# A change to a kernel

A Trainium2 kernel in raw Bass. Each change is traced through the code before it is run; then its result is given, and at the end why.

## The inputs

From the reference program:

~~~python
kernel_name = 'mk_flamingo_gated_d1_seqx_r2_c07e27'
~~~

The reference program's inputs, by name, type and shape:

~~~text
x: float32 [32, 100, 512]
ctx_1024: float32 [32, 722, 512]
g_xattn: float32 [1]
g_ffn: float32 [1]
L0_xattn_wq: float32 [512, 512]
L0_xattn_bq: float32 [512]
L0_xattn_wk: float32 [512, 512]
L0_xattn_bk: float32 [512]
L0_xattn_wv: float32 [512, 512]
L0_xattn_bv: float32 [512]
L0_xattn_wo: float32 [512, 512]
L0_xattn_bo: float32 [512]
L0_ffn_g_info: float32 [12, 2, 512]
L0_ffn_W_qkv: float32 [512, 1536]
L0_ffn_W_proj: float32 [512, 512]
L0_ffn_b_proj: float32 [512]
~~~

## The kernel

This version passes the check below. Parts that the changes do not touch are left out, as marked.

~~~python
from contextlib import ExitStack
import numpy as np
import concourse.bass as bass
# ... lines 4 to 9 stand in the diff
P = 128
B, S, D = 32, 100, 512
C = 722
H, HD = 16, 32
KT = D // P
HPT = P // HD
REG = 5
ROWS = B * S
# ... lines 18 to 24 stand in the diff
    def done(self, instruction):
        instruction.then_inc(self.sem, 1)
        self.n += 1
    def wait(self, engine, back=0):
        engine.wait_ge(self.sem, self.base + (self.n - back))
class Memory:
    def __init__(self, nc, ctx, prefix):
        self.nc, self.ctx, self.prefix = nc, ctx, prefix
    def sb(self, name, shape, dt=F32):
        return self.ctx.enter_context(self.nc.sbuf_tensor(self.prefix + name, shape, dt))
    def ps(self, name, shape):
        return self.ctx.enter_context(self.nc.psum_tensor(self.prefix + name, shape, F32))
    def sem(self, name):
        return self.ctx.enter_context(self.nc.semaphore(self.prefix + name))
def f32(ap):
    return ap.bitcast(F32)
def repeated(ap, dim, times):
    shape = list(ap.shape)
    shape[dim] = times
    return ap.broadcast_to(shape)
def row_of(vector, partitions):
    return repeated(vector.rearrange("(a n) -> a n", a=1), 0, partitions)
def three_products(pe, out, left_hi, left_lo, right_hi, right_lo, first, last):
    pe.matmul(out, left_hi, right_hi, start=first, stop=False)
    pe.matmul(out, left_hi, right_lo, start=False, stop=False)
    return pe.matmul(out, left_lo, right_hi, start=False, stop=last)
GB = 4
GROUPS = B // GB
GS = GB * S
def stage_queries(nc, x, wq, bq, ident_dram, q_parts):
    with ExitStack() as ctx:
        m = Memory(nc, ctx, "q_")
        ident = m.sb("ident", [P, P])
        w_raw = m.sb("w_raw", [P, KT, D])
        w_hi, w_lo = m.sb("w_hi", [P, KT, D], F32R), m.sb("w_lo", [P, KT, D], F32R)
        bias = m.sb("bias", [P, KT])
        eps = m.sb("eps", [P, 1])
        rows = m.sb("rows", [S, GB, D])
# ... lines 63 to 67 left out
        bank = [m.ps(f"bank{i}", [P, 512]) for i in range(8)]
        turned, product = bank[:4], bank[4:]
        loaded, w_split, rows_in = m.sem("loaded"), m.sem("w_split"), m.sem("rows_in")
# ... lines 71 to 75 left out
        q_hi_ready, q_lo_ready, stored = m.sem("q_hi_ready"), m.sem("q_lo_ready"), m.sem("stored")
        block = ctx.enter_context(nc.Block())
        x_groups = x.rearrange("(g r) s d -> g s r d", r=GB)
        @block.sync
        def _(sp):
            sp.dma_start(rows[:], x_groups[0]).then_inc(rows_in, 16)
            sp.dma_start(w_raw[:], wq.rearrange("(k p) n -> p k n", p=P)).then_inc(loaded, 16)
            sp.dma_start(bias[:], bq.rearrange("(k p) -> p k", p=P), allow_slow_non_contiguous=True).then_inc(loaded, 16)
            sp.dma_start(ident[:], ident_dram).then_inc(loaded, 16)
            def store(g):
                sp.wait_ge(q_hi_ready, g * KT + KT)
                sp.wait_ge(q_lo_ready, g * KT + KT)
                for part, t in enumerate((q_hi, q_lo)):
                    dst = q_parts[part].rearrange("(k p) n -> p k n", p=P)
                    sp.dma_start(dst[:, :, bass.ds(g * GS, GS)], f32(t[:])).then_inc(stored, 16)
            with sp.Fori(0, GROUPS - 1) as g:
                sp.wait_ge(normed_ready, g + 1)
                sp.dma_start(rows[:], x_groups[g + 1]).then_inc(rows_in, 16)
                store(g)
            store(GROUPS - 1)
            sp.wait_ge(stored, 32 * GROUPS)
        @block.vector
        def _(dve):
            dve.memset(eps[:], EPS).then_inc(eps_set, 1)
            dve.wait_ge(loaded, 48)
            dve.wait_ge(w_split, 1)
            dve.tensor_tensor(w_lo[:], w_raw[:], w_hi[:], ALU.subtract).then_inc(w_split, 1)
            STEPS = GB + GB + 1
            def normalise(g):
# ... lines 105 to 108 left out
                step.wait(dve)
# ... lines 110 to 114 left out
                step.wait(dve)
                for r in range(GB):
                    last = dve.tensor_scalar(normed[:, r, :], rows[:, r, :], moments[:, r, 0:1],
                                             rstd[:, r:r + 1], ALU.subtract, ALU.mult)
                last.then_inc(normed_ready, 1)
            def split_rows(g):
                for k in range(KT):
                    dve.wait_ge(xt_hi_ready, g * KT + k + 1)
                    dve.tensor_tensor(xt_lo[:, k, :], turned[k][:, 0:GS], xt_hi[:, k, :],
                                      ALU.subtract).then_inc(xt_lo_ready, 1)
            def split_queries(g):
                for k in range(KT):
                    dve.wait_ge(q_hi_ready, g * KT + k + 1)
                    dve.scalar_tensor_tensor(q_lo[:, k, :], product[k][:, 0:GS], bias[:, k:k + 1],
                                             q_hi[:, k, :], ALU.add, ALU.subtract).then_inc(q_lo_ready, 1)
# ... lines 130 to 137 left out
        def _(act):
            act.wait_ge(loaded, 48)
            act.activation(w_hi[:], w_raw[:], ACT.Copy).then_inc(w_split, 1)
            act.wait_ge(eps_set, 1)
            def roots(g):
                act.wait_ge(dve_step, g * (2 * GB + 1) + 2 * GB)
                act.activation(std[:], moments[:, :, 1], ACT.Sqrt, bias=eps[0:S, :]).then_inc(act_std, 1)
            def split_rows(g):
                for k in range(KT):
                    act.wait_ge(turned_ready, g * KT + k + 1)
                    act.activation(xt_hi[:, k, :], turned[k][:, 0:GS], ACT.Copy).then_inc(xt_hi_ready, 1)
            def split_queries(g, stores_before):
                for k in range(KT):
                    act.wait_ge(product_ready, g * KT + k + 1)
                    if k == 0 and stores_before:
                        act.wait_ge(stored, g * 32)
                    act.activation(q_hi[:, k, :], product[k][:, 0:GS], ACT.Identity,
                                   bias=bias[:, k:k + 1]).then_inc(q_hi_ready, 1)
# ... lines 156 to 166 left out
        def _(pe):
            pe.wait_ge(loaded, 48)
            def turn(g):
                pe.wait_ge(normed_ready, g + 1)
                for k in range(KT):
                    for r in range(GB):
                        last = pe.transpose(turned[k][:, r * S:(r + 1) * S],
                                            normed[:, r, k * P:(k + 1) * P], ident[0:S, 0:S])
                    last.then_inc(turned_ready, 1)
            def project(g):
                pe.wait_ge(xt_lo_ready, g * KT + KT)
                for n in range(KT):
                    for k in range(KT):
                        cols = slice(n * P, (n + 1) * P)
                        last = three_products(pe, product[n][:, 0:GS], w_hi[:, k, cols], w_lo[:, k, cols],
                                              xt_hi[:, k, :], xt_lo[:, k, :], k == 0, k == KT - 1)
                    last.then_inc(product_ready, 1)
            turn(0)
            pe.wait_ge(w_split, 2)
            project(0)
            turn(1)
            with pe.Fori(1, GROUPS - 1) as g:
                pe.wait_ge(q_lo_ready, g * KT)
                project(g)
                turn(g + 1)
            pe.wait_ge(q_lo_ready, (GROUPS - 1) * KT)
            project(GROUPS - 1)
CT = -(-C // P)
CPAD = CT * P
C_LAST = C - (CT - 1) * P
HALF = (C // 2 + 1) // 2 * 2
HALVES = (slice(0, HALF), slice(HALF, C))
MAX_HALVES = (slice(0, HALF), slice(C - HALF, C))
STACK = 3 * HD
SROWS = STACK + HPT
VW = 2 * HD + 2
HG = 2
# ... lines 204 to 240 left out
def work_use(kind, index, b):
    if kind == "values":
        return index, A_FIRST + b * A_USES + index
    at = index if kind == "turn" else CT + index
    return (at, at) if b is None else (CT + at, A_FIRST + b * A_USES + CT + at)
def stage_cross(nc, context, wk, bk, wv, ident_dram, neg_ident_dram, q_parts, mix_parts, prob_sums):
    with ExitStack() as ctx:
        m = Memory(nc, ctx, "c_")
        ident = m.sb("ident", [P, P])
        neg_ident = m.sb("neg_ident", [HPT, HPT])
        rows = m.sb("rows", [P, CT, D])
# ... lines 252 to 261 left out
        prob = [m.sb(f"prob{i}", [P, CT, S]) for i in range(2)]
# ... lines 263 to 267 left out
        mix = [m.ps(f"mix{i}", [P, 512]) for i in range(2)]
        shift_bank = mix[0][:, HG * 2 * S:HG * 2 * S + S]
        consts_in, w_hi_done, w_lo_done = m.sem("consts_in"), m.sem("w_hi_done"), m.sem("w_lo_done")
        w_in = [m.sem(f"w_in{n}") for n in range(2)]
# ... lines 272 to 277 left out
        shift_full, shift_done = m.sem("shift_full"), m.sem("shift_done")
        scores_full, exp_hi_done, exp_done = m.sem("scores_full"), m.sem("exp_hi_done"), m.sem("exp_done")
        p_lo_done, mix_done = m.sem("p_lo_done"), m.sem("mix_done")
        mixed_done, stored = m.sem("mixed_done"), m.sem("stored")
        block = ctx.enter_context(nc.Block())
# ... lines 283 to 290 left out
        def _(sp):
# ... lines 292 to 331 left out
        def _(pool):
            fills = [(k_stack[:, :, C:CPAD], 0.0), (k_stack[STACK:SROWS, :, 0:C], 1.0),
                     (v[:, CT - 1, :, :], 0.0), (v[0:C_LAST, CT - 1, :, 2 * HD:2 * HD + 1], 1.0),
                     (v[:, 0:CT - 1, :, 2 * HD + 1:VW], 0.0), (v[:, 0:CT - 1, :, 2 * HD:2 * HD + 1], 1.0)]
            for n, (part, value) in enumerate(fills):
                if n:
                    pool.wait_ge(cleared, n)
                pool.memset(f32(part), value).then_inc(cleared, 1)
# ... lines 340 to 552 left out
def stage_rows(nc, x, mix_parts, prob_sums, inverses, bv, g_xattn, wo, bo, g_info, w_qkv, ident_dram, x1_dram, qkv_dram, sim_dram):
    with ExitStack() as ctx:
        m = Memory(nc, ctx, "r_")
        ident = m.sb("ident", [P, P])
        raw = [m.sb(f"raw{i}", [P, KT, D]) for i in range(4)]
        w_hi = [m.sb(f"w_hi{i}", [P, KT, D], F32R) for i in range(4)]
        w_lo = [m.sb(f"w_lo{i}", [P, KT, D], F32R) for i in range(4)]
        gate, gate_bias = m.sb("gate", [P, 1]), m.sb("gate_bias", [P, D])
# ... lines 561 to 565 left out
        sums = m.sb("sums", [P, H * ROWS // P])
# ... lines 567 to 569 left out
        x1, normed = m.sb("x1", [P, D]), m.sb("normed", [P, D])
        nt_hi, nt_lo = m.sb("nt_hi", [P, KT, P], F32R), m.sb("nt_lo", [P, KT, P], F32R)
        stats, moments, std, rstd = m.sb("stats", [P, 6]), m.sb("moments", [P, 2]), m.sb("std", [P, 1]), m.sb("rstd", [P, 1])
        qkv = m.sb("qkv", [P, 3, D])
# ... lines 574 to 576 left out
        sim = m.sb("sim", [P, 1])
        turned_x, mixed = m.ps("turned_x", [P, KT, P]), m.ps("mixed", [P, D])
        product = [m.ps(f"product{i}", [P, D]) for i in range(3)]
        consts_in, w_hi_done, w_lo_done = m.sem("consts_in"), m.sem("w_hi_done"), m.sem("w_lo_done")
        w_in = [m.sem(f"w_in{i}") for i in range(4)]
        sums_in, sums_done, inv_stored = m.sem("sums_in"), m.sem("sums_done"), m.sem("inv_stored")
        set_up, act_setup, stats_seen = m.sem("set_up"), m.sem("act_setup"), m.sem("stats_seen")
# ... lines 584 to 591 left out
        block = ctx.enter_context(nc.Block())
        @block.sync
        def _(sp):
# ... lines 595 to 650 left out
        def _(pool):
            pool.wait_ge(consts_in, 80)
            def join_attn(t, follows):
                step = Tally(a_step, t * A_STEPS)
                pool.wait_ge(a_in, (t + 1) * 16 * A_LOADS)
                if follows:
                    pool.wait_ge(a_hi, t)
                    pool.wait_ge(a_lo, t)
                step.done(pool.tensor_tensor(attn[:], parts[:, 0, :, :], parts[:, 1, :, :], ALU.add))
                step.wait(pool)
                pool.tensor_tensor(attn[:], attn[:], parts[:, 2, :, :], ALU.mult).then_inc(a_joined, 1)
                pool.wait_ge(a_joined, t + 1)
                step.done(pool.tensor_tensor(attn[:], attn[:], repeated(value_bias[:].unsqueeze(2), 2, P), ALU.add))
            join_attn(0, False)
            with pool.Fori(1, TILES) as t:
                join_attn(t, True)
        @block.scalar
        def _(act):
# ... lines 669 to 680 left out
            def root(t):
                act.wait_ge(x1_step, t * X1_STEPS + X1_STEPS - 1)
                act.activation(std[:], moments[:, 1:2], ACT.Sqrt, bias=eps[:]).then_inc(act_std, 1)
            def split_normed(t):
                act.wait_ge(n_turned, t + 1)
                act.activation(nt_hi[:], turned_x[:], ACT.Copy).then_inc(n_hi, 1)
            def queries(t, stored_before):
                act.wait_ge(q_full, t + 1)
                if stored_before:
                    act.wait_ge(q_stored, 16 * t)
                    act.wait_ge(sim_ready, t)
                act.activation(q_sq[:], product[0][:], ACT.Square).then_inc(q_sq_done, 1)
                act.activation(qkv[:, 0, :], product[0][:], ACT.Copy).then_inc(q_out, 1)
            def keys_values(t, stored_before):
                if stored_before:
                    act.wait_ge(kv_stored, 16 * t)
                for n in (1, 2):
                    act.wait_ge(kv_full, 2 * t + n)
                    act.activation(qkv[:, n, :], product[n][:], ACT.Copy).then_inc(kv_out, 1)
# ... lines 700 to 702 left out
            def body(t, stored_before, more_attn=True):
                split_normed(t)
                root(t + 1)
                queries(t, stored_before)
                query_root(t)
                keys_values(t, stored_before)
                if more_attn:
                    split_attn(t + 2)
# ... lines 711 to 722 left out
        def _(dve):
            dve.wait_ge(sums_in, 16)
            dve.reciprocal(sums[:], sums[:]).then_inc(sums_done, 1)
            for n in range(4):
                dve.wait_ge(w_hi_done, n + 1)
                dve.tensor_tensor(w_lo[n][:], raw[n][:], w_hi[n][:], ALU.subtract).then_inc(w_lo_done, 1)
            dve.wait_ge(consts_in, 80)
            by_head = guide[:].rearrange("p (h d) -> p h d", d=HD)
            step = Tally(set_up)
            step.done(dve.memset(eps[:], EPS))
            dve.tensor_tensor(guide_sq[:], guide[:], guide[:], ALU.mult).then_inc(sim_step, 1)
# ... lines 734 to 736 left out
            dve.wait_ge(act_setup, 2)
            step.done(dve.reciprocal(guide_norm[:, 2, :], guide_norm[:, 1, :]))
            step.wait(dve)
            step.done(dve.tensor_tensor(by_head, by_head, repeated(guide_norm[:, 2, :].unsqueeze(2), 2, HD), ALU.mult))
            step.done(dve.tensor_scalar(gate_bias[:], gate_bias[:], gate[:], None, ALU.mult))
            step.wait(dve)
            def split_attn(t):
                dve.wait_ge(a_hi, t + 1)
                dve.tensor_tensor(at_lo[:], attn[:], at_hi[:], ALU.subtract).then_inc(a_lo, 1)
            def residual(t, stored_before):
# ... lines 747 to 752 left out
                step.wait(dve)
                dve.tensor_tensor(x1[:], x1[:], gate_bias[:], ALU.add).then_inc(x1_ready, 1)
                dve.wait_ge(x1_ready, t + 1)
                step.done(dve.bn_stats(stats[:], x1[:]))
                step.wait(dve)
# ... lines 758 to 761 left out
                step.wait(dve)
# ... lines 763 to 766 left out
            def split_normed(t):
                dve.wait_ge(n_hi, t + 1)
                dve.tensor_tensor(nt_lo[:], turned_x[:], nt_hi[:], ALU.subtract).then_inc(n_lo, 1)
            def query_sums(t):
# ... lines 771 to 775 left out
                step.wait(dve)
                step.done(dve.tensor_reduce(dot_sum[:], q_dot[:].rearrange("p (h d) -> p h d", d=HD), AX.X, ALU.add))
                return step
            def similarity(t, step, stored_before):
                dve.wait_ge(q_root, t + 1)
                step.done(dve.reciprocal(q_norm[:, 1, :], q_norm[:, 0, :]))
                step.wait(dve)
                step.done(dve.tensor_tensor(cosine[:], dot_sum[:], q_norm[:, 1, :], ALU.mult))
                step.wait(dve)
                step.done(dve.tensor_scalar(cosine[:], cosine[:], 1.0 / H, None, ALU.mult))
                step.wait(dve)
                if stored_before:
                    dve.wait_ge(sim_stored, 16 * t)
                dve.tensor_reduce(sim[:], cosine[:], AX.X, ALU.add).then_inc(sim_ready, 1)
            def body(t, more_attn=True):
                split_normed(t)
                residual(t + 1, True)
                similarity(t, query_sums(t), True)
                if more_attn:
                    split_attn(t + 2)
# ... lines 796 to 802 left out
            with dve.Fori(1, TILES - 2) as t:
                body(t)
            body(TILES - 2, False)
            split_normed(TILES - 1)
            similarity(TILES - 1, query_sums(TILES - 1), True)
        @block.tensor
        def _(pe):
            pe.wait_ge(consts_in, 80)
            def mix_attn(t):
                pe.wait_ge(a_lo, t + 1)
                for k in range(KT):
                    last = three_products(pe, mixed[:], at_hi[:, k, :], at_lo[:, k, :], w_hi[0][:, k, :],
                                          w_lo[0][:, k, :], k == 0, k == KT - 1)
                last.then_inc(a_mixed, 1)
            def turn_normed(t):
                pe.wait_ge(normed_ready, t + 1)
                for k in range(KT):
                    last = pe.transpose(turned_x[:, k, :], normed[:, k * P:(k + 1) * P], ident[:])
                last.then_inc(n_turned, 1)
            def project(n):
                for k in range(KT):
                    last = three_products(pe, product[n][:], nt_hi[:, k, :], nt_lo[:, k, :], w_hi[n + 1][:, k, :],
                                          w_lo[n + 1][:, k, :], k == 0, k == KT - 1)
                last.then_inc(q_full if n == 0 else kv_full, 1)
            def project_all(t, follows):
                pe.wait_ge(n_lo, t + 1)
                if follows:
                    pe.wait_ge(q_out, t)
                project(0)
                if follows:
                    pe.wait_ge(kv_out, 2 * t)
                project(1)
                project(2)
            def body(t, follows):
                turn_normed(t)
                mix_attn(t + 1)
                project_all(t, follows)
            pe.wait_ge(w_lo_done, 1)
            mix_attn(0)
            pe.wait_ge(w_lo_done, 4)
            body(0, False)
            with pe.Fori(1, TILES - 1) as t:
                body(t, True)
# ... lines 846 to 852 stand in the diff
        raw = m.sb("raw", [P, KT, D])
# ... lines 854 to 873 stand in the diff
        y = m.sb("y", [S, D])
# ... lines 875 to 976 stand in the diff
            dve.wait_ge(sim_in, 16)
            step.done(dve.memset(ones[:], 1.0))
            step.done(dve.tensor_reduce(ends[:, 0:1], sim[:, REG:S], AX.X, ALU.min))
            step.done(dve.tensor_reduce(ends[:, 1:2], sim[:, REG:S], AX.X, ALU.max))
            dve.wait_ge(ends_turned, 1)
            step.done(dve.tensor_reduce(low_high[:, 0:1], mix_bank[0:1, 0:B], AX.X, ALU.min))
            step.done(dve.tensor_reduce(low_high[:, 1:2], mix_bank[0:1, B:2 * B], AX.X, ALU.max))
            dve.wait_ge(ends_turned, 2)
# ... lines 985 to 1130 stand in the diff
                    last = pe.matmul(turned[0][:, k * S:(k + 1) * S], mixed[:, k * P:(k + 1) * P], fold[:],
                                     start=True, stop=True)
                last.then_inc(o_turned, 1)
# ... lines 1134 to 1163 stand in the diff
    mix_parts = nc.dram_tensor("mix_parts", [2, D, ROWS], F32).ap()
    prob_sums = nc.dram_tensor("prob_sums", [H, ROWS], F32).ap()
    inverses = nc.dram_tensor("inverses", [H, ROWS], F32).ap()
# ... lines 1167 to 1178 stand in the diff
def kernel(**inputs):
    import concourse.bacc as bacc
    from concourse.bass_utils import run_bass_kernel_spmd
    fold = np.zeros((QR, S), np.float32)
    for q in range(S):
        fold[q, q] = 0.5 if q < REG else 1.0
    for q in range(REG):
        fold[S + q, q] = 0.5
    arrays = {name: np.ascontiguousarray(inputs[name]) for name in INPUTS}
    arrays |= {"ident": np.eye(P, dtype=np.float32), "neg_ident": -np.eye(HPT, dtype=np.float32),
               "fold": fold}
    nc = bacc.Bacc("TRN2", target_bir_lowering=False, num_devices=1)
    args = [nc.dram_tensor(f"in_{name}", a.shape, mybir.dt.from_np(a.dtype), kind="ExternalInput").ap()
            for name, a in arrays.items()]
    out = nc.dram_tensor("out", (B, S, D), F32, kind="ExternalOutput").ap()
    flamingo_block(nc, *args, out)
    result = run_bass_kernel_spmd(nc, [{f"in_{name}": a for name, a in arrays.items()}], core_ids=[0])
    return result.results[0]["out"]
~~~

## The check

Each version is built for the chip and then run in the instruction-level simulator with its race detector on. The run must end, and the outputs must be finite and agree with the reference within bounds. A version can fail by a data race, a semaphore race, a deadlock, NaN or inf, wrong values, a read of memory that it has not written, or a refusal by the build. The simulator fills memory that was never written with NaN and refuses most reads of bytes that still belong to an earlier tile.

## Change 1, to the kernel above

~~~diff
--- before.py
+++ after.py
@@ -4,6 +4,7 @@
 from concourse import mybir
 F32 = mybir.dt.float32
 F32R = mybir.dt.float32r
+BF16 = mybir.dt.bfloat16
 ALU = mybir.AluOpType
 ACT = mybir.ActivationFunctionType
 AX = mybir.AxisListType
@@ -18,7 +19,7 @@
 EPS = 1e-5
 LOGIT_SCALE = HD ** -0.5
 THRESHOLD = 0.9
-MASKED = -1e30
+MASKED = 2.0 ** 100
 class Tally:
     def __init__(self, sem, base=0):
         self.sem, self.base, self.n = sem, base, 0
@@ -846,7 +847,8 @@
             turn_normed(TILES - 1)
             project_all(TILES - 1, True)
 QR = S + REG
-def stage_self(nc, qkv_dram, sim_dram, x1_dram, class_dram, g_ffn, w_proj, b_proj, ident_dram, fold_dram, out):
+TW = S + QR
+def stage_self(nc, qkv_dram, sim_dram, x1_dram, table_dram, g_ffn, w_proj, b_proj, ident_dram, fold_dram, out):
     with ExitStack() as ctx:
         m = Memory(nc, ctx, "s_")
         ident, fold = m.sb("ident", [P, P]), m.sb("fold", [QR, S])
@@ -854,20 +856,19 @@
         w_hi, w_lo = m.sb("w_hi", [P, KT, D], F32R), m.sb("w_lo", [P, KT, D], F32R)
         gate, gate_bias = m.sb("gate", [P, 1]), m.sb("gate_bias", [S, D])
         sim = m.sb("sim", [B, S])
-        ends, ends_row, ends_all = m.sb("ends", [B, 2]), m.sb("ends_row", [1, 2]), m.sb("ends_all", [B, 2])
+        ends, ends_all = m.sb("ends", [B, 2]), m.sb("ends_all", [B, 2])
         low_high = m.sb("low_high", [1, 2])
         ones = m.sb("ones", [1, B])
         spread = m.sb("spread", [B, 2])
-        classes = m.sb("classes", [B, QR])
+        classes = m.sb("classes", [B, 2, QR])
+        tables = m.sb("tables", [B, 2, TW], BF16)
+        table = m.sb("table", [2, TW], BF16)
         qk = m.sb("qk", [QR, 2, D])
         values = m.sb("values", [S, D])
         x1 = m.sb("x1", [S, D])
-        key_class, query_class = m.sb("key_class", [QR, S]), m.sb("query_class", [QR, 1])
-        mask = m.sb("mask", [QR, S])
         qt, kt = m.sb("qt", [P, KT, QR]), m.sb("kt", [P, KT, S])
-        logits = m.sb("logits", [QR, HPT, KT, S])
         prob = m.sb("prob", [QR, HPT, KT, S])
-        top, total, inv = m.sb("top", [QR, H]), m.sb("total", [QR, H]), m.sb("inv", [QR, H])
+        shift, total, inv = m.sb("shift", [QR, H]), m.sb("total", [QR, H]), m.sb("inv", [QR, H])
         pt = m.sb("pt", [S, H, QR])
         mixed = m.sb("mixed", [QR, D])
         ot_hi, ot_lo = m.sb("ot_hi", [P, KT, S], F32R), m.sb("ot_lo", [P, KT, S], F32R)
@@ -875,102 +876,128 @@
         scores = m.ps("scores", [P, HPT, 512])
         turned = [m.ps(f"turned{i}", [P, 512]) for i in range(2)]
         mix_bank, proj_bank = m.ps("mix_bank", [P, 512]), m.ps("proj_bank", [P, 512])
-        consts_in, w_split, act_setup = m.sem("consts_in"), m.sem("w_split"), m.sem("act_setup")
+        ident_in, consts_in, w_in = m.sem("ident_in"), m.sem("consts_in"), m.sem("w_in")
+        w_split, gate_ready, bias_ready = m.sem("w_split"), m.sem("gate_ready"), m.sem("bias_ready")
         sim_in, ends_step, ends_turned = m.sem("sim_in"), m.sem("ends_step"), m.sem("ends_turned")
-        class_ready, class_stored = m.sem("class_ready"), m.sem("class_stored")
-        qk_in, v_in, class_in, x1_in = m.sem("qk_in"), m.sem("v_in"), m.sem("class_in"), m.sem("x1_in")
+        tables_ready, tables_stored = m.sem("tables_ready"), m.sem("tables_stored")
+        qk_in, v_in, table_in, x1_in = m.sem("qk_in"), m.sem("v_in"), m.sem("table_in"), m.sem("x1_in")
         q_turned, k_turned, qt_done, kt_done = m.sem("q_turned"), m.sem("k_turned"), m.sem("qt_done"), m.sem("kt_done")
-        scored, mask_done, logit_step, exp_done, inv_done = (
-            m.sem("scored"), m.sem("mask_done"), m.sem("logit_step"), m.sem("exp_done"), m.sem("inv_done"))
+        scored, shift_done, exp_done, inv_done = m.sem("scored"), m.sem("shift_done"), m.sem("exp_done"), m.sem("inv_done")
         p_turned, pt_act, pt_dve = m.sem("p_turned"), m.sem("pt_act"), m.sem("pt_dve")
         mix_full, mixed_done = m.sem("mix_full"), m.sem("mixed_done")
         o_turned, ot_hi_done, ot_lo_done = m.sem("o_turned"), m.sem("ot_hi_done"), m.sem("ot_lo_done")
-        proj_full, y_step, y_ready, stored = m.sem("proj_full"), m.sem("y_step"), m.sem("y_ready"), m.sem("stored")
+        biased, proj_full, y_ready, stored = m.sem("biased"), m.sem("proj_full"), m.sem("y_ready"), m.sem("stored")
         block = ctx.enter_context(nc.Block())
-        LOGIT_STEPS = 3
         @block.sync
         def _(sp):
             sp.dma_start(sim[:], sim_dram.rearrange("(b s) a -> b (s a)", s=S)).then_inc(sim_in, 16)
-            sp.dma_start(ident[:], ident_dram).then_inc(consts_in, 16)
-            sp.dma_start(fold[:], fold_dram).then_inc(consts_in, 16)
-            sp.dma_start(gate[:], row_of(g_ffn, P)).then_inc(consts_in, 16)
-            sp.dma_start(gate_bias[:], row_of(b_proj, S)).then_inc(consts_in, 16)
-            sp.dma_start(raw[:], w_proj.rearrange("(k p) n -> p k n", p=P)).then_inc(consts_in, 16)
+            sp.dma_start(ident[:], ident_dram).then_inc(ident_in, 16)
             def load_qk(b):
                 src = qkv_dram[bass.ds(b * S, S), 0:2 * D].rearrange("s (a n) -> s a n", a=2)
                 sp.dma_start(qk[0:S, :, :], src).then_inc(qk_in, 16)
                 sp.dma_start(qk[S:QR, 0, :], qkv_dram[bass.ds(b * S, REG), 0:D]).then_inc(qk_in, 16)
-            def load_classes(b):
-                sp.dma_start(key_class[:], repeated(class_dram[bass.ds(b, 1), 0:S], 0, QR)).then_inc(class_in, 16)
-                sp.dma_start(query_class[:], class_dram[bass.ds(b, 1), :].rearrange("a (q c) -> (a q) c", c=1),
-                             allow_slow_non_contiguous=True).then_inc(class_in, 16)
+            def load_table(b):
+                sp.dma_start(table[:], table_dram[bass.ds(b, 1)].rearrange("a r n -> (a r) n")).then_inc(table_in, 16)
             def load_values(b):
                 sp.dma_start(values[:], qkv_dram[bass.ds(b * S, S), 2 * D:3 * D]).then_inc(v_in, 16)
             def load_x1(b):
                 sp.dma_start(x1[:], x1_dram[bass.ds(b * S, S), :]).then_inc(x1_in, 16)
             load_qk(0)
             load_values(0)
+            sp.dma_start(gate[:], row_of(g_ffn, P)).then_inc(consts_in, 16)
+            sp.dma_start(gate_bias[:], row_of(b_proj, S)).then_inc(consts_in, 16)
+            sp.dma_start(fold[:], fold_dram).then_inc(consts_in, 16)
+            sp.wait_ge(tables_ready, 1)
+            sp.dma_start(table_dram, tables[:]).then_inc(tables_stored, 16)
+            sp.dma_start(raw[:], w_proj.rearrange("(k p) n -> p k n", p=P)).then_inc(w_in, 16)
+            sp.wait_ge(tables_stored, 16)
+            load_table(0)
             load_x1(0)
-            sp.wait_ge(class_ready, 1)
-            sp.dma_start(class_dram, classes[:]).then_inc(class_stored, 16)
-            sp.wait_ge(class_stored, 16)
-            load_classes(0)
             sp.wait_ge(k_turned, 1)
             load_qk(1)
-            sp.wait_ge(mask_done, 1)
-            load_classes(1)
-            def finish(b):
+            sp.wait_ge(scored, HPT)
+            load_table(1)
+            sp.wait_ge(k_turned, 2)
+            load_qk(2)
+            def store(b):
                 sp.wait_ge(y_ready, b + 1)
                 sp.dma_start(out[bass.ds(b * S, S), :], y[:]).then_inc(stored, 16)
-            with sp.Fori(0, B - 2) as b:
-                sp.wait_ge(k_turned, b + 2)
-                load_qk(b + 2)
+            def body(b, follows=True, more_turns=True):
+                if follows:
+                    store(b - 1)
+                    load_x1(b)
                 sp.wait_ge(mix_full, b + 1)
                 load_values(b + 1)
-                sp.wait_ge(mask_done, b + 2)
-                load_classes(b + 2)
-                finish(b)
-                load_x1(b + 1)
-            sp.wait_ge(mix_full, B - 1)
-            load_values(B - 1)
-            finish(B - 2)
+                if more_turns:
+                    sp.wait_ge(scored, (b + 2) * HPT)
+                    load_table(b + 2)
+            def next_qk(b):
+                sp.wait_ge(k_turned, b + 3)
+                load_qk(b + 3)
+            body(0, False)
+            next_qk(0)
+            with sp.Fori(1, B - 3) as b:
+                body(b)
+                next_qk(b)
+            body(B - 3)
+            body(B - 2, more_turns=False)
+            store(B - 2)
             load_x1(B - 1)
-            finish(B - 1)
+            store(B - 1)
             sp.wait_ge(stored, 16 * B)
-        def turn_use(b, n):
-            return turned[n % 2]
+        @block.gpsimd
+        def _(pool):
+            pool.wait_ge(bias_ready, 1)
+            with pool.Fori(0, B) as b:
+                pool.wait_ge(x1_in, 16 * b + 16)
+                pool.tensor_tensor(x1[:], x1[:], gate_bias[:], ALU.add).then_inc(biased, 1)
         @block.scalar
         def _(act):
-            act.wait_ge(consts_in, 80)
-            act.activation(w_hi[:], raw[:], ACT.Copy).then_inc(w_split, 1)
-            act.activation(gate[:], gate[:], ACT.Tanh).then_inc(act_setup, 1)
             def queries(b):
                 act.wait_ge(q_turned, b + 1)
-                act.activation(qt[:], turned[0][:, 0:KT * QR].rearrange("p (k s) -> p k s", k=KT), ACT.Copy,
-                               scale=LOGIT_SCALE).then_inc(qt_done, 1)
-            def exponentials(b):
-                act.wait_ge(logit_step, b * LOGIT_STEPS + LOGIT_STEPS)
-                act.activation(prob[:].rearrange("p a m s -> p (a m s)"),
-                               logits[:].rearrange("p a m s -> p (a m s)"), ACT.Exp).then_inc(exp_done, 1)
+                act.activation(qt[:], turned[1][:, 0:KT * QR].rearrange("p (k s) -> p k s", k=KT), ACT.Copy,
+                               scale=-LOGIT_SCALE).then_inc(qt_done, 1)
+            def exponentials(b, j, follows=True):
+                if j == 0 and follows:
+                    act.wait_ge(inv_done, b)
+                act.wait_ge(shift_done, b * HPT + j + 1)
+                for k in range(KT):
+                    at = j * KT + k
+                    last = act.activation(prob[:, j, k, :], scores[0:QR, j, k * S:(k + 1) * S], ACT.Exp,
+                                          bias=shift[:, at:at + 1], scale=-1.0, accum_out=total[:, at:at + 1])
+                last.then_inc(exp_done, 1)
             def turn_back(b):
                 for n in (0, 2):
                     act.wait_ge(p_turned, b * HPT + n + 1)
                     act.activation(pt[:, n * HPT:(n + 1) * HPT, :],
-                                   turned[n % 2][0:S, 0:HPT * QR].rearrange("p (j q) -> p j q", j=HPT), ACT.Copy
+                                   turned[0][0:S, 0:HPT * QR].rearrange("p (j q) -> p j q", j=HPT), ACT.Copy
                                    ).then_inc(pt_act, 1)
-            def mix_parts(b):
+            def split_mix(b):
                 act.wait_ge(o_turned, b + 1)
                 act.activation(ot_hi[:], turned[0][:, 0:KT * S].rearrange("p (k s) -> p k s", k=KT), ACT.Copy
                                ).then_inc(ot_hi_done, 1)
+            def body(b, more_scores=True, more_turns=True):
+                turn_back(b)
+                if more_scores:
+                    for j in range(HPT - 1):
+                        exponentials(b + 1, j)
+                split_mix(b)
+                if more_scores:
+                    exponentials(b + 1, HPT - 1)
+                if more_turns:
+                    queries(b + 2)
+            act.wait_ge(consts_in, 48)
+            act.activation(gate[:], gate[:], ACT.Tanh).then_inc(gate_ready, 1)
             queries(0)
-            exponentials(0)
-            with act.Fori(0, B - 1) as b:
-                turn_back(b)
-                queries(b + 1)
-                mix_parts(b)
-                exponentials(b + 1)
-            turn_back(B - 1)
-            mix_parts(B - 1)
+            act.wait_ge(w_in, 16)
+            act.activation(w_hi[:], raw[:], ACT.Copy).then_inc(w_split, 1)
+            for j in range(HPT):
+                exponentials(0, j, False)
+            queries(1)
+            with act.Fori(0, B - 2) as b:
+                body(b)
+            body(B - 2, more_turns=False)
+            body(B - 1, False, False)
         @block.vector
         def _(dve):
             step = Tally(ends_step)
@@ -985,146 +1012,132 @@
             step.done(dve.tensor_copy(ends_all[:], proj_bank[0:B, 0:2]))
             step.wait(dve)
             step.done(dve.tensor_tensor(spread[:, 0:1], ends_all[:, 1:2], ends_all[:, 0:1], ALU.subtract))
-            step.done(dve.memset(classes[:, S:QR], 0.0))
             step.wait(dve)
             step.done(dve.reciprocal(spread[:, 1:2], spread[:, 0:1]))
             step.wait(dve)
             step.done(dve.tensor_scalar(sim[:], sim[:], ends_all[:, 0:1], spread[:, 1:2], ALU.subtract, ALU.mult))
             step.wait(dve)
-            step.done(dve.tensor_scalar(classes[:, 0:S], sim[:], THRESHOLD, None, ALU.is_gt))
+            step.done(dve.tensor_scalar(classes[:, 0, 0:S], sim[:], THRESHOLD, None, ALU.is_gt))
+            step.done(dve.memset(classes[:, 0, S:QR], 0.0))
             step.wait(dve)
-            dve.memset(classes[:, 0:REG], 1.0).then_inc(class_ready, 1)
-            dve.wait_ge(consts_in, 80)
-            dve.wait_ge(w_split, 1)
-            dve.tensor_tensor(w_lo[:], raw[:], w_hi[:], ALU.subtract).then_inc(w_split, 1)
-            dve.wait_ge(act_setup, 1)
-            step.done(dve.tensor_scalar(gate_bias[:], gate_bias[:], gate[0:S, :], None, ALU.mult))
-            step.done(dve.memset(mask[:, 0:REG], 0.0))
+            step.done(dve.memset(classes[:, 0, 0:REG], 1.0))
             step.wait(dve)
+            step.done(dve.tensor_scalar(classes[:, 1, :], classes[:, 0, :], -1.0, 1.0, ALU.mult, ALU.add))
+            step.wait(dve)
+            step.done(dve.tensor_copy(tables[:, :, S:TW], classes[:]))
+            step.done(dve.tensor_scalar(tables[:, 0, 0:S], classes[:, 1, 0:S], MASKED, None, ALU.mult))
+            step.done(dve.tensor_scalar(tables[:, 1, 0:S], classes[:, 0, 0:S], MASKED, None, ALU.mult))
+            step.wait(dve)
+            dve.memset(tables[:, :, 0:REG], 0.0).then_inc(tables_ready, 1)
+            dve.wait_ge(gate_ready, 1)
+            dve.tensor_scalar(gate_bias[:], gate_bias[:], gate[0:S, :], None, ALU.mult).then_inc(bias_ready, 1)
             def keys(b):
                 dve.wait_ge(k_turned, b + 1)
-                dve.tensor_copy(kt[:], turned[1][:, 0:KT * S].rearrange("p (k s) -> p k s", k=KT)
+                dve.tensor_copy(kt[:], mix_bank[:, 0:KT * S].rearrange("p (k s) -> p k s", k=KT)
                                 ).then_inc(kt_done, 1)
-            def make_mask(b):
-                dve.wait_ge(class_in, 32 * b + 32)
-                dve.tensor_scalar(mask[:, REG:S], key_class[:, REG:S], query_class[:], MASKED,
-                                  ALU.not_equal, ALU.mult).then_inc(mask_done, 1)
-            def masked_logits(b):
-                step = Tally(logit_step, b * LOGIT_STEPS)
-                dve.wait_ge(scored, b + 1)
-                dve.wait_ge(mask_done, b + 1)
-                step.done(dve.tensor_tensor(
-                    logits[:], scores[0:QR, :, 0:KT * S].rearrange("p a (m s) -> p a m s", m=KT),
-                    repeated(repeated(mask[:].unsqueeze(1).unsqueeze(1), 1, HPT), 2, KT), ALU.add))
-                step.wait(dve)
-                by_head = logits[:].rearrange("p a m s -> p (a m) s")
-                step.done(dve.tensor_reduce(top[:], by_head, AX.X, ALU.max))
-                step.wait(dve)
-                step.done(dve.tensor_tensor(by_head, by_head, repeated(top[:].unsqueeze(2), 2, S), ALU.subtract))
-            def sums(b):
-                dve.wait_ge(exp_done, b + 1)
-                dve.tensor_reduce(total[:], prob[:].rearrange("p a m s -> p (a m) s"), AX.X, ALU.add
-                                  ).then_inc(inv_done, 1)
-                dve.wait_ge(inv_done, 2 * b + 1)
+            def shifts(b):
+                for j in range(HPT):
+                    dve.wait_ge(scored, b * HPT + j + 1)
+                    dve.tensor_reduce(shift[:, j * KT:(j + 1) * KT],
+                                      scores[0:QR, j, 0:KT * S].rearrange("p (k s) -> p k s", k=KT), AX.X, ALU.min
+                                      ).then_inc(shift_done, 1)
+            def invert(b):
+                dve.wait_ge(exp_done, b * HPT + HPT)
                 dve.reciprocal(inv[:], total[:]).then_inc(inv_done, 1)
             def turn_back(b):
                 for n in (1, 3):
                     dve.wait_ge(p_turned, b * HPT + n + 1)
                     dve.tensor_copy(pt[:, n * HPT:(n + 1) * HPT, :],
-                                    turned[n % 2][0:S, 0:HPT * QR].rearrange("p (j q) -> p j q", j=HPT)
+                                    turned[1][0:S, 0:HPT * QR].rearrange("p (j q) -> p j q", j=HPT)
                                     ).then_inc(pt_dve, 1)
             def weigh(b):
                 dve.wait_ge(mix_full, b + 1)
-                dve.wait_ge(inv_done, 2 * b + 2)
+                dve.wait_ge(inv_done, b + 1)
                 dve.tensor_tensor(mixed[:].rearrange("p (m a d) -> p m a d", a=HPT, d=HD),
                                   mix_bank[0:QR, :].rearrange("p (m a d) -> p m a d", a=HPT, d=HD),
                                   repeated(inv[:].rearrange("p (a m) -> p m a", m=KT).unsqueeze(3), 3, HD),
                                   ALU.mult).then_inc(mixed_done, 1)
-            def mix_parts(b):
+            def split_mix(b):
                 dve.wait_ge(ot_hi_done, b + 1)
                 dve.tensor_tensor(ot_lo[:], turned[0][:, 0:KT * S].rearrange("p (k s) -> p k s", k=KT), ot_hi[:],
                                   ALU.subtract).then_inc(ot_lo_done, 1)
-            def result(b, stored_before):
+            def result(b, stored_before=True):
                 dve.wait_ge(proj_full, b + 1)
-                dve.wait_ge(x1_in, 16 * b + 16)
+                dve.wait_ge(biased, b + 1)
                 if stored_before:
                     dve.wait_ge(stored, 16 * b)
                 dve.scalar_tensor_tensor(y[:], proj_bank[0:S, :], gate[0:S, :], x1[:], ALU.mult, ALU.add
-                                         ).then_inc(y_step, 1)
-                dve.wait_ge(y_step, b + 1)
-                dve.tensor_tensor(y[:], y[:], gate_bias[:], ALU.add).then_inc(y_ready, 1)
-            def body(b, stored_before):
+                                         ).then_inc(y_ready, 1)
+            def body(b, before=2, more_scores=True, more_turns=True):
                 turn_back(b)
-                keys(b + 1)
-                make_mask(b + 1)
+                if before:
+                    result(b - 1, before > 1)
                 weigh(b)
-                masked_logits(b + 1)
-                mix_parts(b)
-                sums(b + 1)
-                result(b, stored_before)
+                if more_scores:
+                    shifts(b + 1)
+                split_mix(b)
+                if more_turns:
+                    keys(b + 2)
+                if more_scores:
+                    invert(b + 1)
             keys(0)
-            make_mask(0)
-            masked_logits(0)
-            sums(0)
-            body(0, False)
-            with dve.Fori(1, B - 1) as b:
-                body(b, True)
-            turn_back(B - 1)
-            weigh(B - 1)
-            mix_parts(B - 1)
-            result(B - 1, True)
+            dve.wait_ge(w_split, 1)
+            dve.tensor_tensor(w_lo[:], raw[:], w_hi[:], ALU.subtract).then_inc(w_split, 1)
+            shifts(0)
+            keys(1)
+            invert(0)
+            body(0, 0)
+            body(1, 1)
+            with dve.Fori(2, B - 2) as b:
+                body(b)
+            body(B - 2, more_turns=False)
+            body(B - 1, more_scores=False, more_turns=False)
+            result(B - 1)
         @block.tensor
         def _(pe):
-            pe.wait_ge(consts_in, 80)
+            pe.wait_ge(ident_in, 16)
             pe.wait_ge(ends_step, 3)
             pe.transpose(mix_bank[0:1, 0:B], ends[:, 0:1], ident[0:B, 0:B])
             pe.transpose(mix_bank[0:1, B:2 * B], ends[:, 1:2], ident[0:B, 0:B]).then_inc(ends_turned, 1)
             pe.wait_ge(ends_step, 5)
             pe.matmul(proj_bank[0:B, 0:2], ones[:], low_high[:], start=True, stop=True).then_inc(ends_turned, 1)
             pe.wait_ge(ends_step, 6)
-            pe.wait_ge(w_split, 2)
+            pe.wait_ge(consts_in, 48)
             def turn_qk(b):
                 pe.wait_ge(qk_in, 32 * b + 32)
                 for k in range(KT):
-                    last = pe.transpose(turned[0][:, k * QR:(k + 1) * QR], qk[:, 0, k * P:(k + 1) * P],
+                    last = pe.transpose(turned[1][:, k * QR:(k + 1) * QR], qk[:, 0, k * P:(k + 1) * P],
                                         ident[0:QR, 0:QR])
                 last.then_inc(q_turned, 1)
                 for k in range(KT):
-                    last = pe.transpose(turned[1][:, k * S:(k + 1) * S], qk[0:S, 1, k * P:(k + 1) * P],
+                    last = pe.transpose(mix_bank[:, k * S:(k + 1) * S], qk[0:S, 1, k * P:(k + 1) * P],
                                         ident[0:S, 0:S])
                 last.then_inc(k_turned, 1)
-            def score(b, follows):
+            def score(b):
+                pe.wait_ge(table_in, 16 * b + 16)
                 pe.wait_ge(qt_done, b + 1)
                 pe.wait_ge(kt_done, b + 1)
-                if follows:
-                    pe.wait_ge(logit_step, (b - 1) * LOGIT_STEPS + 1)
-                for k in range(KT):
-                    for j in range(HPT):
+                for j in range(HPT):
+                    pe.matmul(scores[0:QR, j, 0:KT * S].rearrange("p (k s) -> p k s", k=KT), table[:, S:TW],
+                              repeated(table[:, 0:S].unsqueeze(1), 1, KT), start=True, stop=False)
+                    for k in range(KT):
                         part = slice(j * HD, (j + 1) * HD)
                         last = pe.matmul(scores[0:QR, j, k * S:(k + 1) * S], qt[part, k, :], kt[part, k, :],
-                                         start=True, stop=True)
-                last.then_inc(scored, 1)
-            def turn_probs(b):
-                pe.wait_ge(exp_done, b + 1)
-                for n in range(HPT):
-                    if n == 2:
-                        pe.wait_ge(pt_act, 2 * b + 1)
-                    if n == 3:
-                        pe.wait_ge(pt_dve, 2 * b + 1)
-                    for k in range(KT):
-                        last = pe.transpose(turned[n % 2][0:S, k * QR:(k + 1) * QR], prob[:, n, k, :],
-                                            ident[0:QR, 0:QR])
-                    last.then_inc(p_turned, 1)
-            def mix(b):
-                pe.wait_ge(v_in, 16 * b + 16)
-                pe.wait_ge(pt_act, 2 * b + 2)
-                pe.wait_ge(pt_dve, 2 * b + 2)
-                for n in range(HPT):
-                    for k in range(KT):
-                        cols = slice((k * HPT + n) * HD, (k * HPT + n + 1) * HD)
-                        last = pe.matmul(mix_bank[0:QR, cols], pt[:, n * KT + k, :], values[:, cols],
-                                         start=True, stop=True)
-                last.then_inc(mix_full, 1)
+                                         start=False, stop=(k == KT - 1))
+                    last.then_inc(scored, 1)
+            def turn_probs(b, n):
+                pe.wait_ge(exp_done, b * HPT + n + 1)
+                for k in range(KT):
+                    last = pe.transpose(turned[n % 2][0:S, k * QR:(k + 1) * QR], prob[:, n, k, :],
+                                        ident[0:QR, 0:QR])
+                last.then_inc(p_turned, 1)
+            def mix(b, n):
+                for k in range(KT):
+                    cols = slice((k * HPT + n) * HD, (k * HPT + n + 1) * HD)
+                    last = pe.matmul(mix_bank[0:QR, cols], pt[:, n * KT + k, :], values[:, cols],
+                                     start=True, stop=True)
+                if n == HPT - 1:
+                    last.then_inc(mix_full, 1)
             def fold_mix(b):
                 pe.wait_ge(mixed_done, b + 1)
                 for k in range(KT):
@@ -1134,30 +1147,45 @@
             def project(b, follows):
                 pe.wait_ge(ot_lo_done, b + 1)
                 if follows:
-                    pe.wait_ge(y_step, b)
+                    pe.wait_ge(y_ready, b)
                 for k in range(KT):
                     last = three_products(pe, proj_bank[0:S, :], ot_hi[:, k, :], ot_lo[:, k, :], w_hi[:, k, :],
                                           w_lo[:, k, :], k == 0, k == KT - 1)
                 last.then_inc(proj_full, 1)
-            def body(b, follows):
+            def body(b, follows=True, more_scores=True, more_turns=True):
                 if follows:
                     pe.wait_ge(ot_lo_done, b)
-                turn_probs(b)
-                mix(b)
-                turn_qk(b + 1)
-                score(b + 1, True)
+                turn_probs(b, 0)
+                if more_scores:
+                    pe.wait_ge(qt_done, b + 2)
+                    pe.wait_ge(kt_done, b + 2)
+                turn_probs(b, 1)
+                pe.wait_ge(pt_act, 2 * b + 1)
+                turn_probs(b, 2)
+                pe.wait_ge(v_in, 16 * b + 16)
+                mix(b, 0)
+                pe.wait_ge(pt_dve, 2 * b + 1)
+                turn_probs(b, 3)
+                mix(b, 1)
+                pe.wait_ge(pt_act, 2 * b + 2)
+                mix(b, 2)
+                pe.wait_ge(pt_dve, 2 * b + 2)
+                mix(b, 3)
+                if more_scores:
+                    score(b + 1)
                 fold_mix(b)
+                if more_turns:
+                    turn_qk(b + 2)
                 project(b, follows)
             turn_qk(0)
-            score(0, False)
+            score(0)
+            turn_qk(1)
+            pe.wait_ge(w_split, 2)
             body(0, False)
-            with pe.Fori(1, B - 1) as b:
-                body(b, True)
-            pe.wait_ge(ot_lo_done, B - 1)
-            turn_probs(B - 1)
-            mix(B - 1)
-            fold_mix(B - 1)
-            project(B - 1, True)
+            with pe.Fori(1, B - 2) as b:
+                body(b)
+            body(B - 2, more_turns=False)
+            body(B - 1, more_scores=False, more_turns=False)
 def flamingo_block(nc, x, ctx_1024, g_xattn, g_ffn, wq, bq, wk, bk, wv, bv, wo, bo, g_info, w_qkv, w_proj, b_proj,
                    ident, neg_ident, fold, out):
     q_parts = nc.dram_tensor("q_parts", [2, D, ROWS], F32).ap()
@@ -1167,12 +1195,12 @@
     x1 = nc.dram_tensor("x1", [ROWS, D], F32).ap()
     qkv = nc.dram_tensor("qkv", [ROWS, 3 * D], F32).ap()
     sim = nc.dram_tensor("sim", [ROWS, 1], F32).ap()
-    classes = nc.dram_tensor("classes", [B, QR], F32).ap()
+    tables = nc.dram_tensor("tables", [B, 2, TW], BF16).ap()
     x_rows = x.rearrange("b s d -> (b s) d")
     stage_queries(nc, x, wq, bq, ident, q_parts)
     stage_cross(nc, ctx_1024, wk, bk, wv, ident, neg_ident, q_parts, mix_parts, prob_sums)
     stage_rows(nc, x_rows, mix_parts, prob_sums, inverses, bv, g_xattn, wo, bo, g_info, w_qkv, ident, x1, qkv, sim)
-    stage_self(nc, qkv, sim, x1, classes, g_ffn, w_proj, b_proj, ident, fold, out.rearrange("b s d -> (b s) d"))
+    stage_self(nc, qkv, sim, x1, tables, g_ffn, w_proj, b_proj, ident, fold, out.rearrange("b s d -> (b s) d"))
 INPUTS = ["x", "ctx_1024", "g_xattn", "g_ffn", "L0_xattn_wq", "L0_xattn_bq", "L0_xattn_wk", "L0_xattn_bk",
           "L0_xattn_wv", "L0_xattn_bv", "L0_xattn_wo", "L0_xattn_bo", "L0_ffn_g_info", "L0_ffn_W_qkv",
           "L0_ffn_W_proj", "L0_ffn_b_proj"]
~~~

### Trace

1. The diff, hunk by hunk.
 - Header: `BF16` is added; `MASKED` goes from -1e30 to 2^100.
 - `stage_self` buffers: `TW = 205`; `tables` and `table` are bf16; `shift` replaces `top`; `logits`, `mask`, `key_class`, `query_class` and `ends_row` go.
 - Semaphores: `ident_in`, `w_in`, `tables_*`, `table_in`, `shift_done` and `biased` come; `logit_step`, `mask_done` and `y_step` go.
 - SP: new load order; `load_table` into `table` [2,205]; turns run two batches ahead.
 - Pool: adds `gate_bias` into `x1`.
 - ACT: `queries` reads `turned[1]`; `Exp` reads `scores` per head with bias and accumulator output.
 - DVE: builds `tables`, takes minima, copies keys from `mix_bank`, finishes the result a batch late.
 - PE: a bf16 mask matmul opens each `scores` bank; mixing interleaves with turns.
 - `flamingo_block`: DRAM `tables` [32,2,205] bf16.

2. Set-up counts. DVE reaches `ends_step` 3 after `ones` and two reductions, 5 after `low_high`, 6 after `ends_all`. PE waits `ident_in` 16, then 3, 5 and 6, so `mix_bank` and `proj_bank` are free before `turn_qk(0)`. `ends_row` has no reader in the printed lines.

3. Are the tables complete before SP stores them? A `step.wait` stands between each dependent pair of writes in `classes`, and another before `dve.memset(tables[:, :, 0:REG], 0.0).then_inc(tables_ready, 1)`. SP waits `tables_ready` 1, stores, waits `tables_stored` 16, then loads. Every byte of [2,205] is written: columns 0:100 and 100:205. The ordering holds.

4. Is the mask arithmetic right? Query row 0 holds c and row 1 holds 1-c. Key row 0 holds (1-c)·2^100 and row 1 holds c·2^100. The product is 2^100 where classes differ, else 0, and the five register keys are zero. Queries 100:105 have class 0 and 0:5 class 1. `scale=-LOGIT_SCALE` negates the score, `ALU.min` finds the smallest negated one, and `Exp` with `scale=-1.0` and `bias=shift` gives exp(min - s) ≤ 1. Masked entries saturate to 0, and the sum is at least 1. 2^100 is exact in bf16.

5. `matmul(..., table[:, S:TW], repeated(...), start=True)` writes 105 partitions by 400 columns of bank j; the four `start=False` matmuls add in its column ranges. The Trainium skill's PSUM page says `first_mm` clears the bits of the bank over the quadrants written, so bank j+1 is untouched. Operands are legal: K=2, M=105, N=400 ≤ 512.
 A question remains. The mask matmul starts at partition 0, while head j=1 uses partitions 32:64, both into bank 1. The same page warns that TensorE writes from different row tiles to one bank must not coincide. Nothing but PE queue order separates them. The TensorE page describes matmuls as starting and completing in program order, yet overlapping across row groups. On silicon this is a real risk; in the check it depends on whether the simulator's detector models concurrent row tiles. It stays open as the riskiest point.

6. `turned[1]` and `mix_bank` reuse. Batch 0: `turn_qk(0)`, `score(0)` waits `qt_done` 1 and `kt_done` 1, then `turn_qk(1)` overwrites both. In `body(0)`, `qt_done` 2 and `kt_done` 2 precede `turn_probs(0, 1)` into `turned[1]` and `mix(0, 0)` into `mix_bank`. Then `mixed_done` 1 and `pt_dve` 2 precede `turn_qk(2)`. Middle, b=10: the waits are 12 and 12, then 11 and 22. Last, b=31: no new q or k; `mixed_done` 31 and `pt_dve` 62 were met in batch 30. Closed.

7. `turned[0]`: `ot_lo_done` b precedes `turn_probs(b, 0)`; `pt_act` 2b+1 precedes n=2; `pt_act` 2b+2 precedes `fold_mix`. For n=3 in `turned[1]` the wait is `pt_dve` 2b+1. `split_mix` on DVE follows `ot_hi_done`, so ACT and DVE do not share that bank. In `scores`, ACT follows `shift_done` for its own j while DVE may read j+1, another bank.

8. Could `prob`, `total`, `shift` or `inv` be overwritten early? `exponentials(b+1, 0)` waits `inv_done` b+1, so `total` was consumed. Its `shift_done` wait implies `scored` of b+1, after `turn_probs(b, 3)` on PE, so `prob` is free. `shifts(b+1)` follows `invert(b)`, which waited `exp_done` 4b+4. `score(b+1)` follows PE's wait on `exp_done` 4b+4. `invert(b+1)` comes after `weigh(b)` on DVE and after its intervening waits. No stale read appears.

9. SP trips. Start: table 0, qk 1 after `k_turned` 1, table 1 after `scored` 4, qk 2 after `k_turned` 2. `body(0)`: values 1 after `mix_full` 1, table 2 after `scored` 8; then qk 3 after `k_turned` 3. Fori runs b=1..28, the last loading qk 31. `body(29)` loads table 31 and values 30; `body(30)` loads values 31. Every wait on a load semaphore names its whole total, and the next load follows consumption, so increments cannot mix.

10. Is there a cycle? PE `body(b)` needs `turn_back(b)` from ACT and DVE. DVE then runs `result(b-1)`, whose `proj_full` b came at the end of the previous PE body. `weigh(b)` precedes `shifts(b+1)`; PE issues `score(b+1)` before `fold_mix(b)`. ACT does three exponentials, `split_mix`, then the fourth; DVE has already issued all four minima. PE `turn_qk(b+2)` needs qk loaded in SP's preceding `next_qk`, gated by `k_turned` b+2, already met. `project(b)` waits `y_ready` b from DVE `body(b)`, which is before the split it also needs. PE turns b=0..29 reach batch 31, matching DVE and ACT. No cycle.

11. Result path. Pool waits `bias_ready` and `x1_in` 16b+16, then bumps `biased`. DVE waits `biased` b+1 and `proj_full` b+1. `load_x1(b)` follows `y_ready` b. `body(1, 1)` skips the `stored` wait for batch 0; `body(2)` waits 16 for batch 1. `gate_bias` is scaled after `gate_ready`, which follows `consts_in` 48. Pool touches SBUF only.

12. `w_lo` waits `w_split` 1, ACT having waited `w_in` 16; PE waits 2 before `body(0)`. `logits` leaving frees 6400 bytes a partition, so space shrinks. PSUM totals 4+2+1+1 = 8 banks.

13. Forecast. Every buffer reuse and count traced closes. The riskiest new access is the mask matmul sharing bank j with row tile j, ordered only by the PE queue; a detector strict about row tiles would report a bank conflict. Otherwise the numbers agree with the old formula, and a pass is the likelier outcome. Among ordinary reuse, `pe.wait_ge(kt_done, b + 2)` before `mix(b, 0)` is the line that protects `mix_bank`.

Verdict before the run: it passes the check (chance of passing: 69 in 100).

### Result

The version failed with a data race.

~~~text
PsumBankConflict: PSUM bank conflict (core 0): PE WRITE(s_scores) and the earlier PE WRITE(s_scores) both use PSUM bank 1, partitions 0-31, and nothing orders them: the earlier instruction is PE instruction #15269 and engine PE is only synchronized with PE instructions through #15263. PSUM collision: two Tensor Engine matmuls from different row tiles (stationary operands at SBUF partitions 0 and 32, tiling mode 32x128) write the same PSUM bank quadrant (partitions 0-104 and 0-104) without ordering. The PE array runs different row tiles of one tiling mode concurrently; on trn2 this is NRT error 1004 (PSUM_COLLISION) at 4 or more fp32 columns per matmul and silently wrong sums at 1-2 columns.
Prior Instruction I-3951 :  PE Matmult out=[dt.float32@s_scores_set+512:[[2048, 105], [1, 400]]] in=[dt.bfloat16@s_table_set:[[205, 2], [0, 4], [1, 100]], dt.bfloat16@s_table_set+100:[[205, 2], [1, 105]]] start_tensor_calc=True stop_tensor_calc=False tile_size=(32, 128) tile_position=(0, 0) 
Current Instruction I-3952 :  PE Matmult out=[dt.float32@s_scores_set+512:[[2048, 105], [1, 100]]] in=[dt.float32@s_kt_set+12800:[[400, 32], [1, 100]], dt.float32@s_qt_set+13440:[[420, 32], [1, 105]]] start_tensor_calc=False stop_tensor_calc=False tile_size=(32, 128) tile_position=(32, 0) 
~~~

## Trying a fix

Step 5 found it: I-3951 is the mask matmul at row tile 0, I-3952 the j=1 score matmul at tile 32, both in bank 1 with only queue order. Banks 2 and 3 repeat it. A completed-mask wait before all scores covers the three banks.

~~~diff
--- before.py
+++ after.py
@@ -888,4 +888,5 @@
         o_turned, ot_hi_done, ot_lo_done = m.sem("o_turned"), m.sem("ot_hi_done"), m.sem("ot_lo_done")
         biased, proj_full, y_ready, stored = m.sem("biased"), m.sem("proj_full"), m.sem("y_ready"), m.sem("stored")
+        masked = m.sem("masked")
         block = ctx.enter_context(nc.Block())
         @block.sync
@@ -1119,6 +1120,9 @@
                 pe.wait_ge(kt_done, b + 1)
                 for j in range(HPT):
-                    pe.matmul(scores[0:QR, j, 0:KT * S].rearrange("p (k s) -> p k s", k=KT), table[:, S:TW],
-                              repeated(table[:, 0:S].unsqueeze(1), 1, KT), start=True, stop=False)
+                    last = pe.matmul(scores[0:QR, j, 0:KT * S].rearrange("p (k s) -> p k s", k=KT), table[:, S:TW],
+                                     repeated(table[:, 0:S].unsqueeze(1), 1, KT), start=True, stop=False)
+                last.then_inc(masked, 1)
+                pe.wait_ge(masked, b + 1)
+                for j in range(HPT):
                     for k in range(KT):
                         part = slice(j * HD, (j + 1) * HD)
~~~

The last mask matmul bumps masked once per score call, so the b + 1 wait orders all four masks before any score matmul. Earlier scores in a bank are ordered through scored, shift_done and exp_done before the next mask. Four groups are open together, but in separate banks. The added count ends at 32. The wait depends only on earlier PE work, so no cycle is expected; the main risk is a later fault this one hid. Chance of passing: 84 in 100.

The patched version passed the check.

The pass confirms that the conflict is gone and that the counts raise no new one; the patched version was not run on a chip. The patch cures the fault: `masked` orders the mask writes of all four banks before any score matmul. It orders more than the fault needs: one bank's scores may no longer overlap a later bank's mask, and bank 0's scores, already on the mask's row tile, also wait. The scores of different banks may still overlap each other. A mask stationed at head j's own partitions would need no such wait.

## Why change 1 failed

The rule is in the message and in the Trainium skill's PSUM page: different row tiles of one tiling mode run concurrently, and software must order their writes to one bank and quadrant.

In the earlier kernel bank j received only head j's matmuls, all from partitions 32j, so no two row tiles met in a bank.

A run on a chip would meet this fault: the two writes cover 400 and 100 columns, well above the size at which the page measured the error.

The trace in hindsight. Step 5 found the very pair, then left it open: "in the check it depends on whether the simulator's detector models concurrent row tiles". Step 13 leaned to a pass although it called the bank "ordered only by the PE queue". The TensorE page shows matmuls on different row groups starting about 4 ns apart, so starting and completing in program order still leaves them overlapping.

The printed slices decided it: `table[:, S:TW]` starts at partition 0 for every j, while `part = slice(j * HD, (j + 1) * HD)` starts at 32, 64 and 96 for j = 1, 2, 3. Step 5 did not compare them with the removed loop. The patched version leaves those slices as they are and puts a completion wait between the two groups of matmuls.

To carry over. When a change adds a small-K matmul into a PSUM bank, compare the start partitions of its SBUF operands with those of the other matmuls into that bank and quadrant, whether or not they accumulate together. PE queue order does not protect writes from different row tiles of one tiling mode: give them one row tile, separate banks, or a wait on the earlier matmul's completion.
